# Pacing of the expert-row gathers and of PSUM tile requests in the layer-0 shared expert

A Trainium2 kernel in Tile, reviewed for correctness before it was run.

## The reference

~~~python
import numpy as np
import jax
import jax.numpy as jnp
def _softmax(x, axis=-1):
    return jax.nn.softmax(x, axis=axis)
def _gelu(x):
    return jax.nn.gelu(x, approximate=True)
def _silu(x):
    return jax.nn.silu(x)
def _sigmoid(x):
    return jax.nn.sigmoid(x)
def _layernorm(x, axis=-1, eps=1e-05):
    m = jnp.mean(x, axis=axis, keepdims=True)
    v = jnp.var(x, axis=axis, keepdims=True)
    return (x - m) / jnp.sqrt(v + eps)
def _scatter_add(tgt, idx, src, axis=0):
    return tgt.at[idx].add(src)
def _segment_sum(src, seg, n):
    return jax.ops.segment_sum(src, seg, n)
kernel_name = 'mk_seq_postln_d2_jaxref_r8_3eb1c5'
def setup_inputs(seed: int=0):
    np.random.seed(seed)
    _w = jnp.asarray
    def _L0_attn_setup():
        import jax, jax.numpy as jnp
        import numpy as np
        EPS = 1e-06
        def _rmsnorm(x, scale):
            var = jnp.mean(jnp.square(x), axis=-1, keepdims=True)
            return x * jax.lax.rsqrt(var + EPS) * scale
        key = jax.random.key(seed)
        ks = jax.random.split(key, 6)
        B, S, D, H, Dh = (2, 256, 128, 16, 64)
        x = jax.random.normal(ks[0], (B, S, D), dtype=jnp.float32)
        norm_scale = jnp.ones((D,), dtype=jnp.float32)
        wq = jax.random.normal(ks[1], (D, H, Dh), dtype=jnp.float32) / np.sqrt(D)
        wk = jax.random.normal(ks[2], (D, H, Dh), dtype=jnp.float32) / np.sqrt(D)
        wv = jax.random.normal(ks[3], (D, H, Dh), dtype=jnp.float32) / np.sqrt(D)
        w_out = jax.random.normal(ks[4], (H, Dh, D), dtype=jnp.float32) / np.sqrt(H * Dh)
        b_out = jnp.zeros((D,), dtype=jnp.float32)
        return {'x': x, 'norm_scale': norm_scale, 'wq': wq, 'wk': wk, 'wv': wv, 'w_out': w_out, 'b_out': b_out}
    _L0_attn_in = _L0_attn_setup()
    def _L0_ffn_setup():
        import jax, jax.numpy as jnp
        import numpy as np
        D = 128
        H = 256
        E = 8
        TOP_K = 2
        N_SHARED = 1
        B, S = (2, 128)
        key = jax.random.key(seed)
        ks = jax.random.split(key, 12)
        sc = 0.02
        return {'hidden': jax.random.normal(ks[0], (B, S, D), jnp.float32), 'router_w': jax.random.normal(ks[1], (D, E), jnp.float32) * sc, 'router_b': jnp.zeros((E,), jnp.float32), 'sw1': jax.random.normal(ks[2], (D, H), jnp.float32) * sc, 'sb1': jnp.zeros((H,), jnp.float32), 'sw2': jax.random.normal(ks[3], (H, D), jnp.float32) * sc, 'sb2': jnp.zeros((D,), jnp.float32), 'rw1': jax.random.normal(ks[4], (E, D, H), jnp.float32) * sc, 'rb1': jnp.zeros((E, H), jnp.float32), 'rw2': jax.random.normal(ks[5], (E, H, D), jnp.float32) * sc, 'rb2': jnp.zeros((E, D), jnp.float32)}
    _L0_ffn_in = _L0_ffn_setup()
    def _L1_attn_setup():
        import jax, jax.numpy as jnp
        import numpy as np
        N_HEADS = 16
        SCALE = 8.0
        key = jax.random.key(seed)
        k1, k2, k3, k4 = jax.random.split(key, 4)
        b, n, d_model, inner = (8, 256, 128, 128)
        x = jax.random.normal(k1, (b, n, d_model), dtype=jnp.float32)
        Wqkv = jax.random.normal(k2, (3 * inner, d_model), dtype=jnp.float32) * (1.0 / np.sqrt(d_model))
        Wproj = jax.random.normal(k3, (d_model, inner), dtype=jnp.float32) * (1.0 / np.sqrt(inner))
        bproj = jax.random.normal(k4, (d_model,), dtype=jnp.float32) * 0.01
        return {'x': x, 'Wqkv': Wqkv, 'Wproj': Wproj, 'bproj': bproj}
    _L1_attn_in = _L1_attn_setup()
    def _L1_ffn_setup():
        import jax, jax.numpy as jnp
        import numpy as np
        B, S, D, E, K = (4, 256, 128, 8, 2)
        H = 4 * D
        key = jax.random.key(seed)
        k0, k1, k2, k3 = jax.random.split(key, 4)
        x = jax.random.normal(k0, (B, S, D), dtype=jnp.float32)
        router_w = jax.random.normal(k1, (E, D), dtype=jnp.float32) * 0.02
        w1 = jax.random.normal(k2, (E, H, D), dtype=jnp.float32) * 0.02
        w2 = jax.random.normal(k3, (E, D, H), dtype=jnp.float32) * 0.02
        return {'x': x, 'router_w': router_w, 'w1': w1, 'w2': w2}
    _L1_ffn_in = _L1_ffn_setup()
    _d = {'L0_attn_x': _L0_attn_in['x'], 'L0_attn_norm_scale': _L0_attn_in['norm_scale'], 'L0_attn_wq': _L0_attn_in['wq'], 'L0_attn_wk': _L0_attn_in['wk'], 'L0_attn_wv': _L0_attn_in['wv'], 'L0_attn_w_out': _L0_attn_in['w_out'], 'L0_attn_b_out': _L0_attn_in['b_out'], 'L0_ffn_router_w': _L0_ffn_in['router_w'], 'L0_ffn_router_b': _L0_ffn_in['router_b'], 'L0_ffn_sw1': _L0_ffn_in['sw1'], 'L0_ffn_sb1': _L0_ffn_in['sb1'], 'L0_ffn_sw2': _L0_ffn_in['sw2'], 'L0_ffn_sb2': _L0_ffn_in['sb2'], 'L0_ffn_rw1': _L0_ffn_in['rw1'], 'L0_ffn_rb1': _L0_ffn_in['rb1'], 'L0_ffn_rw2': _L0_ffn_in['rw2'], 'L0_ffn_rb2': _L0_ffn_in['rb2'], 'L1_attn_Wqkv': _L1_attn_in['Wqkv'], 'L1_attn_Wproj': _L1_attn_in['Wproj'], 'L1_attn_bproj': _L1_attn_in['bproj'], 'L1_ffn_router_w': _L1_ffn_in['router_w'], 'L1_ffn_w1': _L1_ffn_in['w1'], 'L1_ffn_w2': _L1_ffn_in['w2']}
    _x0 = _d['L0_attn_x']
    _d['L0_attn_x'] = jax.random.normal(jax.random.fold_in(jax.random.key(seed), 1), (16, 256, 128), dtype=_x0.dtype)
    del _x0
    return _d
def reference(L0_attn_x, L0_attn_norm_scale, L0_attn_wq, L0_attn_wk, L0_attn_wv, L0_attn_w_out, L0_attn_b_out, L0_ffn_router_w, L0_ffn_router_b, L0_ffn_sw1, L0_ffn_sb1, L0_ffn_sw2, L0_ffn_sb2, L0_ffn_rw1, L0_ffn_rb1, L0_ffn_rw2, L0_ffn_rb2, L1_attn_Wqkv, L1_attn_Wproj, L1_attn_bproj, L1_ffn_router_w, L1_ffn_w1, L1_ffn_w2):
    def _L0_attn_ref(x, norm_scale, wq, wk, wv, w_out, b_out):
        import jax, jax.numpy as jnp
        import numpy as np
        EPS = 1e-06
        def _rmsnorm(x, scale):
            var = jnp.mean(jnp.square(x), axis=-1, keepdims=True)
            return x * jax.lax.rsqrt(var + EPS) * scale
        dtype = x.dtype
        softmax_dtype = jnp.float32
        h = _rmsnorm(x, norm_scale)
        q = jnp.einsum('bsd,dhe->bshe', h, wq)
        k = jnp.einsum('bsd,dhe->bshe', h, wk)
        v = jnp.einsum('bsd,dhe->bshe', h, wv)
        head_dim = q.shape[-1]
        scale = head_dim ** (-0.5)
        q = (q * scale).astype(softmax_dtype)
        kf = k.astype(softmax_dtype)
        weights = jnp.einsum('bqhd,bkhd->bhqk', q, kf)
        weights = jax.nn.softmax(weights, axis=-1).astype(dtype)
        new_vals = jnp.einsum('bhqk,bkhd->bqhd', weights, v).astype(dtype)
        out = jnp.einsum('bqhe,hed->bqd', new_vals, w_out) + b_out
        return out
    def _L0_ffn_ref(hidden, router_w, router_b, sw1, sb1, sw2, sb2, rw1, rb1, rw2, rb2):
        import jax, jax.numpy as jnp
        import numpy as np
        D = 128
        H = 256
        E = 8
        TOP_K = 2
        N_SHARED = 1
        B, S = (2, 128)
        b, s, d = hidden.shape
        T = b * s
        flat = hidden.reshape(T, d)
        router_logits = flat @ router_w + router_b
        router_probs = jax.nn.softmax(router_logits, axis=-1)
        topk_probs, topk_idx = jax.lax.top_k(router_probs, TOP_K)
        weights = jnp.zeros_like(router_probs).at[jnp.arange(T)[:, None], topk_idx].add(topk_probs)
        sh = jax.nn.gelu(flat @ sw1 + sb1, approximate=False)
        shared_out = (sh @ sw2 + sb2) / N_SHARED
        h1 = jax.nn.gelu(jnp.einsum('td,edh->teh', flat, rw1) + rb1[None], approximate=False)
        expert_out = jnp.einsum('teh,ehd->ted', h1, rw2) + rb2[None]
        mixed = jnp.einsum('ted,te->td', expert_out, weights)
        return (shared_out + mixed).reshape(b, s, d)
    def _L1_attn_ref(x, Wqkv, Wproj, bproj):
        import jax, jax.numpy as jnp
        import numpy as np
        N_HEADS = 16
        SCALE = 8.0
        b, n, _ = x.shape
        qkv = jnp.einsum('bnm,fm->bnf', x, Wqkv)
        qkv = qkv.reshape(b, n, N_HEADS, -1)
        dh = qkv.shape[3] // 3
        q, k, v = (qkv[..., :dh], qkv[..., dh:2 * dh], qkv[..., 2 * dh:])
        scores = jnp.einsum('bnhd,bngd->bnhg', q, k) / SCALE
        attn = jax.nn.softmax(scores, axis=-1)
        out = jnp.einsum('bnhg,bngd->bnhd', attn, v)
        out = out.reshape(b, n, -1)
        return jnp.einsum('bni,mi->bnm', out, Wproj) + bproj
    def _L1_ffn_ref(x, router_w, w1, w2):
        import jax, jax.numpy as jnp
        import numpy as np
        B, S, D, E, K = (4, 256, 128, 8, 2)
        H = 4 * D
        b, s, d = x.shape
        e = router_w.shape[0]
        logits = jnp.einsum('bsd,ed->bse', x, router_w)
        probs = jax.nn.softmax(logits, axis=-1)
        topk_vals, topk_idx = jax.lax.top_k(probs, K)
        x_flat = x.reshape(b * s, d)
        vals = topk_vals.reshape(b * s, K)
        idx = topk_idx.reshape(b * s, K)
        out = jnp.zeros_like(x_flat)
        for eid in range(e):
            w = jnp.sum(jnp.where(idx == eid, vals, jnp.zeros((), x.dtype)), axis=-1)
            h = jax.nn.gelu(x_flat @ w1[eid].T, approximate=False)
            y = h @ w2[eid].T
            out = out + w[:, None] * y
        return out.reshape(b, s, d)
    x = L0_attn_x
    x = _layernorm(x + _L0_attn_ref(x, L0_attn_norm_scale, L0_attn_wq, L0_attn_wk, L0_attn_wv, L0_attn_w_out, L0_attn_b_out), axis=-1)
    x = _layernorm(x + _L0_ffn_ref(x, L0_ffn_router_w, L0_ffn_router_b, L0_ffn_sw1, L0_ffn_sb1, L0_ffn_sw2, L0_ffn_sb2, L0_ffn_rw1, L0_ffn_rb1, L0_ffn_rw2, L0_ffn_rb2), axis=-1)
    x = _layernorm(x + _L1_attn_ref(x, L1_attn_Wqkv, L1_attn_Wproj, L1_attn_bproj), axis=-1)
    x = _layernorm(x + _L1_ffn_ref(x, L1_ffn_router_w, L1_ffn_w1, L1_ffn_w2), axis=-1)
    return x
_drawn_inputs = setup_inputs
def setup_inputs(seed=0):
    import zlib
    import numpy as np
    out = dict(_drawn_inputs(seed))
    spreads = {'L0_attn_norm_scale': (1.0, 0.2),
     'L0_attn_b_out': (0.0, 0.1),
     'L0_ffn_router_b': (0.0, 0.631),
     'L0_ffn_sb1': (0.0, 0.51),
     'L0_ffn_sb2': (0.0, 0.1),
     'L0_ffn_rb1': (0.0, 0.8),
     'L0_ffn_rb2': (0.0, 0.34)}
    factors = {'L0_ffn_rw1': 6.506,
     'L0_ffn_rw2': 5.839,
     'L1_attn_bproj': 5.695,
     'L1_ffn_router_w': 5.284,
     'L1_ffn_w1': 4.695,
     'L1_ffn_w2': 4.652}
    for name, (base, spread) in spreads.items():
        noise = np.random.default_rng([zlib.crc32(name.encode()), seed]).standard_normal(out[name].shape)
        drawn = base * np.exp(spread * noise) if base else spread * noise
        out[name] = jnp.asarray(drawn.astype(out[name].dtype))
    for name, factor in factors.items():
        out[name] = (out[name] * factor).astype(out[name].dtype)
    return out
~~~

## The kernel before

This version deadlocked:

~~~text
DeadlockException: Deadlock detected!
Tile wa_4199 (needed by I-4200, InstDMACopy from kernel.py::820) is waiting for a slot of tag 'wa' (without tag= or offset=, a tile's tag is its name) of pool 'sb' (bufs=4); all of that tag's slots are held by wa_4054, wa_4066, wa_4078, wa_4090.
Tile pv4_0_2_3993 (needed by I-3994, InstMatmult from kernel.py::383) is waiting for a slot of tag 'm' of pool 'ps_m' (bufs=2); all of that tag's slots are held by po0_3980, py1_3963.
If the tiles on a line above must be live at the same time, raise bufs= for their tag or give some of them another tag.
  line 1384, in kernel: with tile.TileContext(nc) as tc:
~~~

Parts that the change does not touch are left out, as marked.

~~~python
from contextlib import ExitStack
import concourse.bass as bass
import concourse.tile as tile
from concourse import mybir
from concourse.bass import ts
from concourse.masks import make_identity
from concourse._compat import with_exitstack
FP = mybir.dt.float32
AF = mybir.ActivationFunctionType
ALU = mybir.AluOpType
AX = mybir.AxisListType
PSUM = bass.MemoryType.PSUM
P = 128
D = 128
NTOK = 16 * 256
GT = 512
NG = NTOK // GT
NC = GT // P
NE = 8
NE0 = 9
HC0 = 2
HC1 = 4
NP = 8
DH = 64
NH1, DH1 = 16, 8
LAST = NG - 1
PARTS = [(g, 0, NC) for g in range(LAST)] + [(LAST, 0, NC // 2)]
WAVES = (((0,), (1, 2), (3, 4), (5, 6, 7)), ((0, 1, 2, 3, 4), (5, 6, 7)))
# ... lines 29 to 53 left out
):
    nc = tc.nc
    def grouped(ap, g):
        return ap[ts(g, GT), :].rearrange("(b p c) d -> p b (c d)", b=2, p=P)
    const = ctx.enter_context(tc.tile_pool(name="const", bufs=1))
    sb = ctx.enter_context(tc.tile_pool(name="sb", bufs=2))
    sm = ctx.enter_context(tc.tile_pool(name="sm", bufs=2))
    ps_s = ctx.enter_context(tc.tile_pool(name="ps_s", bufs=2, space=PSUM))
    ps_t = ctx.enter_context(tc.tile_pool(name="ps_t", bufs=2, space=PSUM))
    ps_m = ctx.enter_context(tc.tile_pool(name="ps_m", bufs=2, space=PSUM))
    xg = []
    for g in range(NG):
        xg.append(const.tile([P, NC, D], FP, tag=f"x{g}", name=f"x{g}"))
    def load_x(g):
        nc.sync.dma_start(out=xg[g].rearrange("p (b c) d -> p b (c d)", b=2), in_=grouped(x, g))
    def loaded(name, shape, src):
        t = const.tile(shape, FP, tag=name, name=name)
# ... lines 71 to 93 left out
    ident = const.tile([P, P], FP, tag="ident", name="ident")
    make_identity(nc, ident)
    mhalf = const.tile([P, NC], FP, tag="mhalf", name="mhalf")
    nc.gpsimd.memset(mhalf, -0.5)
    falling = const.tile([P, NE], FP, tag="falling", name="falling")
    nc.gpsimd.iota(falling, pattern=[[-1, NE]], base=NE, channel_multiplier=0, allow_small_or_imprecise_dtypes=True)
    earlier = const.tile([P, P], FP, tag="earlier", name="earlier")
# ... lines 101 to 104 left out
    ones = const.tile([P, P], FP, tag="ones", name="ones")
    nc.gpsimd.memset(ones, 1.0)
    CS = [[sum(PARTS[i][2] for i in w) for w in ws] for ws in WAVES]
    NTS = [[2 * c + 7 for c in cs] for cs in CS]
    CM, NTM = max(map(max, CS)), max(map(max, NTS))
    nc.gpsimd.tensor_tensor(earlier, earlier, ones, ALU.subtract)
    going = const.tile([P, NE, CM], FP, tag="going", name="going")
    nc.gpsimd.memset(going, 1.0)
    nc.gpsimd.memset(going[:, :, 0:1], 0.0)
    both = const.tile([P, NE, CM], FP, tag="both", name="both")
    nc.gpsimd.memset(both, 0.0)
    upto = const.tile([P, NE, NE], FP, tag="upto", name="upto")
# ... lines 117 to 119 left out
    count = const.tile([P, NTM], FP, tag="count", name="count")
    nc.gpsimd.iota(count, pattern=[[1, NTM]], base=0, channel_multiplier=0, allow_small_or_imprecise_dtypes=True)
    count128 = const.tile([P, CM], FP, tag="count128", name="count128")
    nc.gpsimd.iota(count128, pattern=[[P, CM]], base=0, channel_multiplier=0, allow_small_or_imprecise_dtypes=True)
    clear = const.tile([P, D], FP, tag="clear", name="clear")
    nc.gpsimd.memset(clear, 0.0)
    apart = const.tile([P, 1], FP, tag="apart", name="apart")
# ... lines 127 to 133 left out
    INF = float("inf")
    KEYS = {
# ... lines 136 to 171 left out
    PACE = [0.4] * 16
    BY_TIME = {}
    now = [0]
    COPY = 0.0
    SUMS = 0.0
    FAVOUR = 0.0
    SWITCH, SWITCH_BACK = 0.4, 0.0
    clk = {"PE": 0.0, "DVE": 0.0, "ACT": 0.0, "POOL": 0.0, "SP": 0.0}
    table = ["exp"]
    ends = {"t": [0.0] * 2, "m": [0.0] * 2, "s": [0.0] * 2}
    end = {}
    SETUP = {"PE": 0.05, "DVE": 0.03, "ACT": 0.03, "POOL": 0.03, "SP": 0.0}
# ... lines 184 to 197 left out
    def opened(tag):
        ends[tag].append(INF)
        return tag, len(ends[tag]) - 1
    def closed(place, at):
        ends[place[0]][place[1]] = at
# ... lines 203 to 208 left out
    EITHER = ("DVE", "ACT")
# ... lines 210 to 220 left out
    class Strand:
        def __init__(self, steps, key):
            self.steps, self.key = steps, key
            running.append(self)
            self.due = next(steps, None)
            running.pop()
        def start(self):
# ... lines 228 to 233 left out
            for need in self.due[2:]:
                if need == "gelu":
                    at = max(at, clk["ACT"] + (SWITCH if table[0] != "gelu" else -0.9))
                elif need == "exp":
                    at = max(at, clk["ACT"] + SWITCH_BACK) if table[0] != "exp" else at
# ... lines 239 to 246 left out
    def begin(steps, key):
        st = Strand(steps, key)
        if st.due is not None:
            strands.append(st)
    def everything():
        while strands:
            best = min(strands, key=lambda st: (st.start() + st.key[0], st.key))
            assert best.start() < INF
            running.append(best)
            best.due = next(best.steps, None)
            running.pop()
            if best.due is None:
                strands.remove(best)
    DENSE = len(WAVES[0])
    held = []
    def taken(name, most=1):
        yield (lambda: INF if held.count(name) >= most else 0.0), None
        held.append(name)
    class Ring:
        def __init__(self, tag, bufs):
            self.tag, self.bufs, self.next, self.done = tag, bufs, 0, {}
        def free(self):
            i = self.next - self.bufs
            return 0.0 if i < 0 else self.done.get(i, INF)
        def tile(self, shape, name):
            self.next += 1
            return sb.tile(shape, FP, tag=self.tag, name=name, bufs=self.bufs), self.next - 1
    def powered(var, scale, eps, tag, at):
        n = var.shape[1]
        v = sm.tile([P, n], FP, tag=f"{tag}_v", name=f"{tag}_v", bufs=1 if tag == "ln0" else 2)
        nc.vector.tensor_scalar(v, var, scale, eps, ALU.mult, ALU.add)
        at = work("DVE", 0.2, at)
        yield at, "POOL"
        r = sm.tile([P, n], FP, tag=f"{tag}_r", name=f"{tag}_r", bufs=1 if tag == "ln0" else 2)
        nc.gpsimd.tensor_tensor(r, v, mhalf[:, 0:n], ALU.pow)
        return r, work("POOL", 1.1, at)
    def normed(y, o, tag, at):
        n = y.shape[1]
        yield at, "DVE"
        st = sm.tile([P, n, 6], FP, tag=f"{tag}_st", name=f"{tag}_st", bufs=1 if tag == "ln0" else 2)
        mv = sm.tile([P, n, 2], FP, tag=f"{tag}_mv", name=f"{tag}_mv", bufs=1 if tag == "ln0" else 2)
# ... lines 288 to 300 left out
        nb = sm.tile([P, n], FP, tag=f"{tag}_nb", name=f"{tag}_nb", bufs=1 if tag == "ln0" else 2)
        nc.gpsimd.tensor_tensor(nb, mv[:, :, 0], r, ALU.mult)
        nc.gpsimd.tensor_scalar(nb, nb, -1.0, 1.0, ALU.mult, ALU.mult)
        at = work("POOL", 0.5, at)
        for c in range(n):
            nc.scalar.activation(o[:, c, :], y[:, c, :], AF.Identity, bias=nb[:, c : c + 1], scale=r[:, c : c + 1])
        return work("ACT", 0.35 * n, at)
    def across(src, ring, at):
        yield (lambda: max(at, ring.free())), "PE", "t"
        n = src.shape[1]
        s, i = ring.tile([P, n * P], ring.tag)
        t = ps_t.tile([P, n * P], FP, tag="t", name="t_x")
# ... lines 313 to 322 left out
    LAG = 4
    UNITS = [(g, p, b) for g in range(LAST) for p in range(NP) for b in range(2)]
# ... lines 325 to 327 left out
    def after(*names):
        return lambda: max(end.get(n, INF) for n in names)
    def normalised(g):
        yield from taken("y1")
        yield 0.0, "ACT"
        ss = sm.tile([P, NC], FP, tag="ss", name=f"ss{g}")
        xn = sb.tile([P, NC, D], FP, tag="y1", name=f"xn{g}", bufs=1)
# ... lines 335 to 344 left out
        else:
            for c in range(NC):
                nc.scalar.activation(xn[:, c, :], xg[g][:, c, :], AF.Identity, scale=r[:, c : c + 1])
            at = work("ACT", 1.4, at)
        nc.gpsimd.tensor_tensor(xg[g], xg[g], bout_s.unsqueeze(1).to_broadcast([P, NC, D]), ALU.add)
        work("POOL", 1.3, at, one=1.3)
        yield at, "PE", "t"
        t = ps_t.tile([P, GT], FP, tag="t", name="t_h")
# ... lines 353 to 357 left out
        hT[g] = sb.tile([P, GT], FP, tag="hT", name=f"hT{g}")
# ... lines 359 to 365 left out
    def projected(g, p, w, name, to):
        yield after(("h", g)), "PE", "m"
        pq = ps_m.tile([P, GT], FP, tag="m", name=f"p{name}{g}_{p}")
        nc.tensor.matmul(pq, w[:, ts(p, P)], hT[g], start=True, stop=True)
        to[g, p] = sb.tile([P, GT], FP, tag=f"{name}T", name=f"{name}T{g}_{p}")
        begin(copy_out(opened("m"), to[g, p], pq, work("PE", 0.86), name, g, p), key("copy qk"))
    def projected2(p, b):
        yield after(("h", LAST)), "PE", "m"
        pq = ps_m.tile([P, 2, 256], FP, tag="m", name=f"pqk{p}_{b}")
        for i, w in enumerate((wq_s, wk_s)):
            nc.tensor.matmul(pq[:, i], w[:, ts(p, P)], hT[LAST][:, ts(b, 256)], start=True, stop=True)
        to = sb.tile([P, 2, 256], FP, tag="kT" if p % 2 else "qT", name=f"qkT{p}_{b}")
        qT[LAST, p, b], kT[LAST, p, b] = to[:, 0], to[:, 1]
        begin(copy_out(opened("m"), to, pq, work("PE", 0.86), "qk", p, b), key("copy qk"))
    def values(g, half, c):
        yield after(("h", g)), "PE", "m"
        pv = ps_m.tile([P, 512], FP, tag="m", name=f"pv{g}_{half}_{c}")
        nc.tensor.matmul(pv, hT[g][:, ts(c, P)], wv_s[:, ts(half, 512)], start=True, stop=True)
        vs[g, half, c] = sb.tile([P, 512], FP, tag="v", name=f"v{g}_{half}_{c}", bufs=9)
        begin(copy_out(opened("m"), vs[g, half, c], pv, work("PE", 0.86), "v", g, half, c), key("copy v"))
    def softmax(u, place, at):
        yield at, "DVE"
        nm[u] = sm.tile([P, 4], FP, tag="nm", name=f"nm{u}", bufs=4)
# ... lines 389 to 392 left out
        pr[u] = sb.tile([P, 4, 256], FP, tag="pr", name=f"pr{u}", bufs=LAG + 2)
        su[u] = sm.tile([P, 4], FP, tag="su", name=f"su{u}", bufs=4)
# ... lines 395 to 405 left out
        rs = sm.tile([P, 4], FP, tag="rs", name=f"rs{u}", bufs=4)
        nc.vector.reciprocal(rs, su[u])
        at = work("DVE", 0.2, at)
        yield at, "POOL"
        for i in range(4):
            nc.gpsimd.tensor_scalar(pr[u][:, i, :], pr[u][:, i, :], rs[:, i : i + 1], 1.0, ALU.mult, ALU.mult)
        end["p", u] = work("POOL", 1.85, at, one=0.46)
    def scores(u):
        g, p, b = UNITS[u]
# ... lines 415 to 420 left out
        sc[u] = ps_s.tile([P, 2, 2, 256], FP, tag="s", name=f"s{u}")
        for qc in range(2):
            for j in range(2):
                part = slice(j * DH, (j + 1) * DH)
                nc.tensor.matmul(
                    sc[u][:, j, qc, :],
                    q[part, ts(qc, P)],
                    k[part, :],
                    start=True,
                    stop=True,
                )
        begin(softmax(u, opened("s"), work("PE", 1.1)), key("softmax"))
    def turn(u):
        pT[u] = []
        for j in range(2):
            yield after(("p", u)), "PE", "t"
            t = ps_t.tile([P, 2, 256], FP, tag="t", name=f"t{u}_{j}")
# ... lines 438 to 440 left out
            s = sb.tile([P, 2, 256], FP, tag="pT", name=f"pT{u}_{j}", bufs=4)
            begin(copy_out(opened("t"), s, t, work("PE", 0.44), "t", u, j), key("copy p"))
            pT[u].append(s)
    def attended(u):
        units = [UNITS[u], UNITS[u + 1]]
# ... lines 446 to 449 left out
        oT[name[1:]] = sb.tile([P, 2, 256], FP, tag="oT", name="oT%d_%d" % (u // 16, u % 16), bufs=6)
        po = ps_m.tile([P, 2, 256], FP, tag="m", name=f"po{u}")
# ... lines 452 to 463 left out
    def project(g, half):
# ... lines 465 to 467 left out
        py = ps_m.tile([P, NC, D], FP, tag="m", name=f"py{g}_{half}")
# ... lines 469 to 473 left out
        if half == 0:
            ya[g] = sb.tile([P, NC, D], FP, tag="ya", name=f"ya{g}", bufs=1)
# ... lines 476 to 482 left out
    def project2(b):
        yield after(*(("o", LAST, p, b) for p in range(0, NP, 2)), *([("x", LAST - 1)] if b == 0 else [])), "PE", "m"
        py = ps_m.tile([P, 2, D], FP, tag="m", name=f"py{LAST}_{b}")
# ... lines 486 to 495 left out
    def summed2(b, place, py, at):
        yield at, "DVE"
        x = xg[LAST][:, 2 * b : 2 * b + 2, :]
        y = sb.tile([P, 2, D], FP, tag="ya", name=f"ya{LAST}_{b}", bufs=1)
# ... lines 500 to 502 left out
    def attention0():
# ... lines 504 to 508 left out
        N = len(UNITS) // 2
# ... lines 510 to 558 left out
    def logits(xT, rw, rb, lg, at):
        yield at, "PE", "m"
        n = lg.shape[1]
        pl = ps_m.tile([P, n, NE], FP, tag="m", name="pl")
# ... lines 563 to 571 left out
    def small(shape, name, dt=FP, bufs=1):
        return sm.tile(shape, dt, tag=f"r_{name}", name=f"r_{name}", bufs=bufs)
    def tagged(r, name, dt=FP):
        return (f"{name}0", dt, 2) if r.layer == 0 else (f"{name}1_{r.wave}", dt, 1)
    SCRATCH = max(48 * CM + 16, 56 * max(CS[0]) + 120)
    def chosen(r, lg, layer, C, at):
        scratch = small([P, SCRATCH], "scratch")
        def cut(start, *shape):
# ... lines 580 to 582 left out
            t = scratch[:, start : start + size]
            return t.rearrange("p (a b) -> p a b", b=shape[1]) if len(shape) == 2 else t
        r.cut = cut
        K = C * NE
# ... lines 587 to 618 left out
    def route(r, lg, layer, C, NT, at):
# ... lines 620 to 632 left out
        pc = ps_m.tile([P, K + NE], FP, tag="m", name="pc")
# ... lines 634 to 663 left out
        nc.vector.tensor_tensor(pm, first, tot.unsqueeze(1).to_broadcast(wide), ALU.mult)
        pos = small([P, 2, C], "pos")
        nc.vector.tensor_reduce(pos, pm, AX.X, ALU.add)
        r.pos = small([P, 2, C], *tagged(r, "pi", I32))
        nc.vector.tensor_copy(r.pos, pos)
        r.at = at = work("DVE", 2.3, at)
        begin(send(r), key("w send", w))
# ... lines 671 to 682 left out
        if layer == 0:
# ... lines 684 to 695 left out
            r.w = small([P, C, NE0], "w0", FP, 2)
            nc.gpsimd.memset(r.w[:, :, NE:NE0], 1.0)
            nc.vector.tensor_tensor(r.w[:, :, 0:NE], m.rearrange("p e c -> p c e"), pb, ALU.mult)
            r.weighed = work("DVE", 1.8, at)
    def chunks_of(r):
        return [(g, c0 + c) for g, c0, n in (PARTS[i] for i in WAVES[r.layer][r.wave]) for c in range(n)]
    def place_of(r, part):
        ws = WAVES[r.layer][r.wave]
        return sum(PARTS[i][2] for i in ws[: ws.index(part)])
    def send(r):
        layer, w = r.layer, r.wave
        key = f"send{layer}_{w}"
        for c, (g, cc) in enumerate(chunks_of(r)):
            for k in range(2):
                yield r.at, "POOL"
                nc.gpsimd.memset(apart, 0.0)
                i = nc.gpsimd.indirect_dma_start(
                    out=rows[layer][w][:, :],
                    out_offset=bass.IndirectOffsetOnAxis(ap=r.pos[:, k, c : c + 1], axis=0),
                    in_=xg[g][:, cc, :],
                    in_offset=None,
                )
                tc.declare_no_dep(i.ins, group=key, reason="no two of them write the same row")
                tc.add_to_no_dep_group(key, i.ins)
                at = work("POOL", 1.25, r.at)
        r.sent = at + 2.5
    def tokens(part):
        g, c0, n = PARTS[part]
        return xg[g][:, c0 : c0 + n]
    def gathered(r, part, at):
        layer, w = r.layer, r.wave
        x, n, c0 = tokens(part), PARTS[part][2], place_of(r, part)
        stage(f"w gathered {layer}", w, part)
        yield from taken("y")
        ys = {}
        for c in range(n):
            for k in range(2):
                yield at, "POOL"
                y = sb.tile([P, D], FP, tag="y", name="y", bufs=4)
                nc.gpsimd.indirect_dma_start(
                    out=y,
                    out_offset=None,
                    in_=outs[layer][w][:, :],
                    in_offset=bass.IndirectOffsetOnAxis(ap=r.pos[:, k, c0 + c : c0 + c + 1], axis=0),
                )
                ys[c, k] = y, work("POOL", 1.23, at) + 3.0
        for c in range(n):
            got = max(ys[c, 0][1], ys[c, 1][1])
            yield got, "DVE"
            for k in range(2):
                gate = r.gate[:, k, c0 + c : c0 + c + 1]
                nc.vector.scalar_tensor_tensor(x[:, c], ys[c, k][0], gate, x[:, c], ALU.mult, ALU.add)
            at = work("DVE", 0.74, got, ports=True)
        held.remove("y")
        stage("w normed", w, part)
        return at
    QT = 4
    urgent = []
    LISTS = {
        "xq": Ring("xq", 2),
        "xT": Ring("xqT", 2),
        "wa": Ring("wa", 4),
        "wb": Ring("wb", 4),
        "h": Ring("h", 5),
        "y": Ring("yq", 2),
    }
    def lists(r):
        layer, w = r.layer, r.wave
        yields = layer == 1 and w == 0
        if not yields:
            urgent.append(w)
        yield (lambda: INF if "lists" in held or (yields and urgent) else 0.0), None
        held.append("lists")
        if not yields:
            urgent.remove(w)
        rings = LISTS
        hidden = (HC0, HC1)[layer] * P
        nh = hidden // P
        w1, w2 = (w1_0, w2_0) if layer == 0 else (w1_1, w2_1)
        w1 = w1.rearrange("e d h -> (e d) h")
        w2 = w2.rearrange("e h d -> (e h) d")
        NT = NTS[layer][w]
        starts = list(range(0, NT, QT))
        number = [min(NT, t0 + QT) - t0 for t0 in starts]
        N = len(starts)
        xqs, was, wbs, hs, xTs = {}, {}, {}, {}, {}
        gelued = {}
        downs = [0]
        XQ, XT, WA, WB, H, Y = (rings[n] for n in ("xq", "xT", "wa", "wb", "h", "y"))
# ... lines 785 to 792 left out
        def second(e):
            return w2[bass.ds(e * hidden, hidden), :].rearrange("(c p) d -> p c d", p=P)
        def loads_rows():
            for i in range(N):
                t0, n = starts[i], number[i]
                yield (lambda: INF if i > 0 and (i, 0) not in was else max(r.sent, XQ.free())), "SP"
                free = XQ.free()
                t, k = XQ.tile([P, QT, D], "xq")
# ... lines 801 to 805 left out
        def loads_first():
            for i in range(N):
                if yields and i > 0 and urgent:
                    yield (lambda: INF if downs[0] < i else 0.0), None
                    held.remove("lists")
                    yield (lambda: INF if urgent or "lists" in held else 0.0), None
                    held.append("lists")
                for q in range(number[i]):
                    ring = WB if q % 2 and layer == 0 else WA
# ... lines 815 to 817 left out
                    wa, k = ring.tile([P, 4, P], "wa")
                    if layer == 0:
# ... lines 820 to 822 left out
                        wa = wa[:, 0:2]
                    nc.sync.dma_start(out=wa.rearrange("p c h -> p (c h)"), in_=w1[bass.ds(e * P, P), :])
                    was[i, q] = wa, k, moved(131072 * (1 + layer), r.listed, free, us=0.45 + 0.4 * layer)
        def loads_second():
            for i in range(N):
                for q in range(number[i]):
                    yield (lambda: INF if (i, q) not in was else WB.free()), "SP"
                    free = WB.free()
                    wb, k = WB.tile([P, 4, P], "wb")
                    nc.sync.dma_start(out=wb, in_=second(expert_of(starts[i] + q)))
                    wbs[i, q] = wb, k, moved(262144, free, us=0.85)
        def turns():
            for i in range(N):
                n = number[i]
                yield (lambda: max(xqs[i][2], XT.free()) if i in xqs else INF), "PE", "t"
                xq, k, at = xqs[i]
                free = XT.free()
                xT, kT = XT.tile([P, QT, P], "xqT")
                px = ps_t.tile([P, QT, P], FP, tag="t", name="px")
# ... lines 842 to 847 left out
        per = 4 // nh
        def gelu(i, qs, place, ph, h, at):
            yield max(at, r.weighed if layer == 0 else 0.0), "ACT", "gelu"
            if layer == 1:
                nc.scalar.activation(h[:, 0], ph[:, 0], AF.Gelu)
                done = function(0.62, "gelu", at)
            else:
                for q in qs:
                    for c in range(nh):
                        b = r.bias[:, starts[i] + q, c : c + 1]
                        nc.scalar.activation(h[:, q - qs[0], c, :], ph[:, q - qs[0], c, :], AF.Gelu, bias=b)
                done = function(0.36 * nh * len(qs), "gelu", at, r.weighed)
            closed(place, done)
            for q in qs:
                gelued[i, q] = done
        def firsts():
            for i in range(N):
                n = number[i]
                for q0 in range(0, n, per):
                    qs = range(q0, min(n, q0 + per))
                    yield (
                        lambda: INF
                        if i not in xTs or any((i, q) not in was for q in qs)
                        else max(xTs[i][2], H.free(), *(was[i, q][2] for q in qs))
                    ), "PE", "m"
                    place, free = opened("m"), H.free()
                    ph = ps_m.tile([P, per, nh, P], FP, tag="m", name="ph")
                    h, k = H.tile([P, per, nh, P], "h")
                    for q in qs:
                        for c in range(nh):
                            nc.tensor.matmul(
                                ph[:, q - q0, c, :], was[i, q][0][:, c, :], xTs[i][0][:, q, :], start=True, stop=True
                            )
                    at = work("PE", 0.224 * nh * len(qs), xTs[i][2], free, *(was[i, q][2] for q in qs))
                    for q in qs:
                        hs[i, q] = h[:, q - q0], k
                        if layer:
                            WA.done[was[i, q][1]] = at
                    begin(gelu(i, qs, place, ph, h, at), key("w gelu", w))
                XT.done[xTs[i][1]] = at
        def seconds():
            for i in range(N):
                n = number[i]
                yield (
                    lambda: max(max(wbs[i, q][2] if (i, q) in wbs else INF, gelued.get((i, q), INF)) for q in range(n))
                ), "PE", "m"
                po = ps_m.tile([P, QT, D], FP, tag="m", name="po_e")
# ... lines 895 to 906 left out
        def stored(i, place, po, at):
# ... lines 908 to 910 left out
            y, k = Y.tile([P, QT, D], "yq")
            at = closed(place, copied(y[:, 0:n, :], po[:, 0:n, :], at, free))
            yield at, "SP"
            nc.sync.dma_start(
                out=outs[layer][w][t0 * P : (t0 + n) * P, :].rearrange("(t p) d -> p t d", p=P),
                in_=y[:, 0:n, :],
            )
            Y.done[k] = r.stored[i] = moved(n * 65536, at, row=512)
        yield (lambda: r.listed), None
        begin(loads_first(), key("w loads", w))
        begin(loads_rows(), key("w loads", w))
        if layer:
            begin(loads_second(), key("w loads", w))
        begin(turns(), key(f"w turns {layer}", w))
        begin(firsts(), key(f"w firsts {layer}", w))
        begin(seconds(), key(f"w seconds {layer}", w))
        yield (lambda: 0.0 if len(r.stored) == N else INF), None
        return max(r.stored.values())
    def shared(x, r, xT, c0):
        n = x.shape[1]
        urgent.append(r.wave)
        stage("w shared", r.wave)
        yield from taken("lists")
        urgent.remove(r.wave)
        yield r.weighed, "PE", "t"
        pw = ps_t.tile([NE0, n * P], FP, tag="t", name="pw")
        for c in range(n):
            nc.tensor.transpose(pw[:, ts(c, P)], r.w[:, c0 + c, :], ident)
        place, at = opened("t"), work("PE", 0.12 * n, r.weighed)
        yield at, EITHER
        wT, kw = LISTS["xT"].tile([NE0, n * P], "wT")
        closed(place, copied(wT, pw, at))
        hs = []
        yield 0.0, "PE", "m", "gelu"
        for c in range(HC0):
            free = ends["m"][-2]
            place = opened("m")
            ph = ps_m.tile([P, n * P], FP, tag="m", name="ph0")
            nc.tensor.matmul(ph, w1_0s[:, ts(c, P)], xT, start=True, stop=True)
            at = work("PE", 0.215 * n, free if free < INF else 0.0)
            h, k = LISTS["h"].tile([P, n * P], "h0")
            LISTS["h"].done[k] = 0.0
            nc.scalar.activation(h, ph, AF.Gelu, bias=b1_0s[:, NE, c : c + 1])
            at = closed(place, function(0.3 + 0.11 * n, "gelu", at))
            hs.append(h)
        yield at, "PE", "m"
        po = ps_m.tile([P, n, D], FP, tag="m", name="po0")
        for t in range(n):
            nc.tensor.matmul(po[:, t, :], wT[:, ts(t, P)], b2_0s, start=True, stop=False)
            for c in range(HC0):
                nc.tensor.matmul(po[:, t, :], hs[c][:, ts(t, P)], w2_0s[:, c, :], start=False, stop=(c == HC0 - 1))
        place, at = opened("m"), work("PE", 0.75 * n, at)
        LISTS["xT"].done[kw] = 0.0
        held.remove("lists")
        yield (lambda: max(at, r.sent)), "DVE"
        nc.vector.tensor_tensor(x, po, x, ALU.add)
        closed(place, work("DVE", 0.2 + 0.14 * n, at, r.sent))
    xT0_ring, xT_ring = Ring("xT0", 2), Ring("xT", 3)
    xT0_half = Ring("xT0_half", 1)
    qkv_ring, sc_ring, prod_ring, o_ring = Ring("qkv", 4), Ring("sc", 4), Ring("prod", 3), Ring("o1", 2)
    HALF = NH1 // 2
    def chunk1(w, c, o, qv, kv, at, sums):
        q3 = qv[:, 0].rearrange("p (h d) -> p h d", d=DH1)
        k3 = qv[:, 1].rearrange("p (g d) -> p g d", d=DH1)
        v3 = qv[:, 2].rearrange("p (d g) -> p d g", g=NH1)
        sums_at, place = [], None
        for j in range(2):
            yield (lambda: max(at, prod_ring.free(), sc_ring.free() if j == 0 else 0.0)), "DVE"
            if j == 0:
                sc1, ks = sc_ring.tile([P, NH1, NH1], "sc")
                if "over" in end and clk["PE"] + SUMS < max(clk["DVE"], at) and ends["s"][-2] < clk["PE"] + 1.0:
                    ps = ps_s.tile([P, NH1, NH1], FP, tag="s", name="s1")
                    place = opened("s")
            full = [P, HALF, NH1, DH1]
            m, km = prod_ring.tile(full, "qk_prod")
# ... lines 986 to 1002 left out
            prod_ring.done[km] = work("PE", 1.8, at)
            sums_at.append(prod_ring.done[km])
        if sums_at:
            at = max(sums_at)
        yield at, "DVE"
        mx = sm.tile([P, NH1], FP, tag="c_mx", name="c_mx", bufs=4)
# ... lines 1009 to 1011 left out
        if place is None:
            yield at, ("POOL", "DVE")
            e, us = ("POOL", 0.6) if max(clk["POOL"], at) <= max(clk["DVE"], at) + FAVOUR else ("DVE", 0.4)
            (nc.gpsimd if e == "POOL" else nc.vector).tensor_tensor(
                sc1, sc1, mx.unsqueeze(2).to_broadcast(wide), ALU.subtract
            )
            at = work("POOL", us, at, one=us) if e == "POOL" else work("DVE", us, at, ports=True)
        else:
            yield at, "DVE"
# ... lines 1021 to 1026 left out
        rs = sm.tile([P, NH1], FP, tag="c_rs", name="c_rs", bufs=4)
# ... lines 1028 to 1039 left out
        for j in range(2):
            yield (lambda: max(at, prod_ring.free())), ("POOL", "DVE")
            e, us = "POOL", 2.35
            if max(clk["DVE"], at) + 1.25 + FAVOUR < max(clk["POOL"], at) + 2.35:
                e, us = "DVE", 1.25
            full = [P, HALF, DH1, NH1]
            m, km = prod_ring.tile(full, "av_prod")
            (nc.gpsimd if e == "POOL" else nc.vector).tensor_tensor(
                m,
                sc1[:, ts(j, HALF)].unsqueeze(2).to_broadcast(full),
                v3.unsqueeze(1).to_broadcast(full),
                ALU.mult,
            )
            at2 = work("POOL", us, at, one=us) if e == "POOL" else work("DVE", us, at, ports=True)
            begin(heads(j, m, km, at2), key("w sums", w))
        yield (lambda: max(mine.values()) if len(mine) == 3 else INF), "DVE"
        sc_ring.done[ks] = 0.0
        qkv_ring.done[kv] = 0.0
# ... lines 1058 to 1060 left out
    def attention1(x, w, at):
# ... lines 1062 to 1064 left out
        o, ko = o_ring.tile([P, n, D], "o1")
        xT, kx, at = yield from across(x, xT_ring, at)
        yield at, "POOL"
        nc.gpsimd.tensor_tensor(x, x, bproj_s.unsqueeze(1).to_broadcast([P, n, D]), ALU.add)
        work("POOL", 0.1 + 0.3 * n, at, one=0.1 + 0.3 * n)
        def qkv(c, place, pq, o, qv, kv, at):
            yield at, EITHER
# ... lines 1072 to 1074 left out
        for c in range(n):
            yield (lambda: max(at, qkv_ring.free())), "PE", "m"
            qv, kv = qkv_ring.tile([P, 3, D], "qkv")
            pq = ps_m.tile([P, 3, D], FP, tag="m", name="pqkv")
            nc.tensor.matmul(pq, xT[:, ts(c, P)], wqkv_s, start=True, stop=True)
            begin(qkv(c, opened("m"), pq, o, qv, kv, work("PE", 0.66, at)), key("w qkv", w))
        xT_ring.done[kx] = 0.0
        yield (lambda: max(sums.values()) if len(sums) == n else INF), None
        oT1, kx, at = yield from across(o, xT_ring, max(sums.values()))
        o_ring.done[ko] = 0.0
# ... lines 1085 to 1087 left out
        py = ps_m.tile([P, n, D], FP, tag="m", name="py1")
# ... lines 1089 to 1093 left out
        y = sb.tile([P, n, D], FP, tag="y1", name="y1", bufs=1)
# ... lines 1095 to 1099 left out
    def routing(layer, w):
        r = Routing()
        r.layer, r.wave = layer, w
        r.sent = r.listed = r.weighed = INF
        r.stored = {}
        return r
    lg1, ready1, numbered = {}, {}, {}
    def wave(w):
        parts, C = WAVES[0][w], CS[0][w]
        yield from taken("front")
        lg = sm.tile([P, C, NE], FP, tag="lg0", name="lg0")
        r = routing(0, w)
        xTs, numbers = {}, []
        for i in parts:
            g, c0, n = PARTS[i]
            name = ("x", g) if g < LAST else ("x", g, 0)
            yield after(name), "PE"
            ring = xT0_ring if n == NC else xT0_half
            xTs[i], kx, at = yield from across(tokens(i), ring, end[name])
            numbers.append((ring, kx))
            c = place_of(r, i)
            at = yield from logits(xTs[i], rw0_s, rb0_s, lg[:, c : c + n, :], at)
# ... lines 1122 to 1130 left out
        for i in parts:
            begin(middle(r, i), key("w gathered 0", w, i))
        yield (lambda: 0.0 if all(i in ready1 for i in parts) else INF), None
        held.remove("routed0")
    def middle(r, part):
        at = yield from gathered(r, part, max(r.stored.values()))
        x = tokens(part)
        yield from taken("n0")
        at = yield from normed(x, x, "n0", at)
        held.remove("n0")
        at = yield from attention1(x, r.wave, at)
        xT, kx, at = yield from across(x, xT_ring, at)
        r1 = routed1[[part in ws for ws in WAVES[1]].index(True)]
        c, n = place_of(r1, part), x.shape[1]
        at = yield from logits(xT, rw1_s, None, lg1[r1.wave][:, c : c + n, :], at)
        xT_ring.done[kx] = 0.0
        ready1[part] = at
    def wave1(r):
        w, parts = r.wave, WAVES[1][r.wave]
        yield (lambda: max(ready1.get(i, INF) for i in parts)), None
        at = max(ready1[i] for i in parts)
        yield from taken("route")
# ... lines 1153 to 1155 left out
        for i in parts:
            begin(last(r, i), key("w gathered 1", w, i))
    def last(r, part):
        g, c0, n = PARTS[part]
        at = yield from gathered(r, part, max(r.stored.values()))
        yield from taken("y1")
        y = sb.tile([P, n, D], FP, tag="y1", name="ye", bufs=1)
        at = yield from normed(tokens(part), y, "n1", at)
        held.remove("y1")
        yield at, "SP"
        b = c0 // 2
        nc.sync.dma_start(
            out=grouped(out, g)[:, b : b + n // 2], in_=y.rearrange("p (b c) d -> p b (c d)", b=n // 2)
# ... lines 1169 to 1171 left out
    for i in range(len(WAVES[1])):
        routed1.append(routing(1, i))
        lg1[i] = sm.tile([P, CS[1][i], NE], FP, tag=f"lg1_{i}", name=f"lg1_{i}", bufs=1)
    there = {}
    used = {}
    ORDER = [tuple(range(NE)) + (NE,), (4, 5, 6, 7, 0, 1, 2, 3)]
    heads_of = (wq_s, wk_s, wv_s, wout_s.rearrange("p c d -> p (c d)"))
    def resident(layer):
        for e in ORDER[layer]:
# ... lines 1181 to 1190 left out
            elif e >= 4:
                yield after("over"), "SP"
                at = 0.0
                t = sb.tile([P, 2, 4, P], FP, tag="pr", name="wd", bufs=LAG + 2)
                w1, w2 = t[:, 0], t[:, 1]
            else:
                before = (2 * e, 2 * e + 1)
                yield (lambda: max(used.get(k, INF) for k in before)), "SP"
                at = max(used[k] for k in before)
                t = heads_of[e].rearrange("p (c d) -> p c d", d=P)
# ... lines 1201 to 1205 left out
    class Turns:
# ... lines 1207 to 1209 left out
        def free(self):
            i = self.next - len(self.order)
            return 0.0 if i < 0 else self.done.get(i, INF)
        def tile(self, shape, name):
            tag = self.order[self.next % len(self.order)]
            self.next += 1
            return sb.tile(shape, FP, tag=tag, name=name, bufs=self.bufs[tag]), self.next - 1
    HS = Turns([("oT", 6), ("qT", 2), ("kT", 2), ("pT", 4)])
    w = DENSE
    def gates(r, lg, layer, b, at):
# ... lines 1220 to 1227 left out
        if layer == 0:
            nc.gpsimd.memset(r.w[:, :, NE:NE0], 1.0)
            yield at + 0.3, "PE", "t"
            pw = ps_t.tile([NE0, 256], FP, tag="t", name="pw")
# ... lines 1232 to 1235 left out
            if "wT" not in used:
                used["wT"] = sb.tile([NE0, 256], FP, tag="hT", name="d_wT")
            r.wT = used["wT"]
            r.turned = closed(place, copied(r.wT, pw, at))
    def dense(layer, b, r, x, xT, at):
        nh = (HC0, HC1)[layer]
        done, hs = {}, {}
        def gelu(e, j, place, ph, h, at):
            yield at, "ACT", "gelu"
            if layer == 0:
                for c in range(2):
                    nc.scalar.activation(h[:, c], ph[:, c], AF.Gelu, bias=b1_0s[:, e, c : c + 1])
                at = function(0.9, "gelu", at)
            else:
                nc.scalar.activation(h, ph, AF.Gelu)
                at = function(0.62, "gelu", at)
            hs[e, j] = *hs[e, j], closed(place, at)
        def firsts():
            for e in ORDER[layer]:
                for j in range(nh // 2):
                    yield (lambda: max(at, HS.free(), there[layer, e][2] if (layer, e) in there else INF)), "PE", "s"
                    w1, _, got = there[layer, e]
                    place, free = opened("s"), HS.free()
                    ph = ps_s.tile([P, 2, 256], FP, tag="s", name="ph_d")
                    h, k = HS.tile([P, 2, 256], "h_d")
                    hs[e, j] = h, k
                    for c in range(2):
                        nc.tensor.matmul(ph[:, c, :], w1[:, 2 * j + c, :], xT, start=True, stop=True)
                    begin(gelu(e, j, place, ph, h, work("PE", 0.88, at, free, got)), key("d gelu", w, b))
        def seconds():
            for e in ORDER[layer]:
                ready = lambda: max(hs[e, j][2] if len(hs.get((e, j), ())) == 3 else INF for j in range(nh // 2))
                yield (lambda: max(ready(), r.weighed, r.turned if e == NE else 0.0)), "PE", "m"
                at = ready()
                po = ps_m.tile([P, 2, D], FP, tag="m", name="po_d")
# ... lines 1271 to 1296 left out
        begin(seconds(), key("d seconds", w, b))
        yield (lambda: max(done.values()) if len(done) == len(ORDER[layer]) else INF), None
        return max(done.values())
    def sequence(b=1):
# ... lines 1301 to 1303 left out
        for layer in range(2):
            stage("d route", w, b)
            lg = sm.tile([P, 2, NE], FP, tag="d_lg", name="d_lg")
            at2 = yield from logits(xT, *((rw0_s, rb0_s) if layer == 0 else (rw1_s, None)), lg, at)
            r = routing(layer, w)
            r.turned = INF
            begin(gates(r, lg, layer, b, at2), key("d route", w, b))
            if layer == 0:
# ... lines 1312 to 1322 left out
        y = sb.tile([P, 2, D], FP, tag="y1", name="ye", bufs=1)
# ... lines 1324 to 1329 left out
    begin(attention0(), key("heads"))
    begin(resident(0), key("d loads", w))
    begin(resident(1), key("d loads", w))
    begin(sequence(), key("d normed", w))
    for i in range(len(WAVES[0])):
        begin(wave(i), key("w shared", i))
    for r in routed1:
# ... lines 1337 to 1339 left out
def kernel(**inputs):
# ... lines 1341 to 1376 left out
    for name, v in arrays.items():
        v = np.ascontiguousarray(v)
        given[f"in_{name}_dram"] = v
        args.append(
            nc.dram_tensor(f"in_{name}_dram", v.shape, mybir.dt.from_np(v.dtype), kind="ExternalInput").ap()
        )
    args.append(nc.dram_tensor("out_dram", (NTOK, D), FP, kind="ExternalOutput").ap())
# ... lines 1384 to 1388 left out
~~~

## The change

The kernel emits its instructions from many cooperating strands, each of which announces the slot it needs before it takes it. The change moves the row gathers of `gathered` into their own strand, which runs at most two chunks ahead of the vector-engine adds, so the four `y` buffers are never asked for early. It also makes the shared expert announce its need of an `m` PSUM slot once per hidden chunk, so that every matmul tile is admitted under the same rule.

~~~diff
--- before.py
+++ after.py
@@ -726,27 +726,31 @@
         layer, w = r.layer, r.wave
         x, n, c0 = tokens(part), PARTS[part][2], place_of(r, part)
         stage(f"w gathered {layer}", w, part)
         yield from taken("y")
-        ys = {}
+        ys, done = {}, []
+        AHEAD = 2
+        def loads(at):
+            for c in range(n):
+                for k in range(2):
+                    yield (lambda: at if c < AHEAD else max(at, done[c - AHEAD]) if len(done) > c - AHEAD else INF), "POOL"
+                    y = sb.tile([P, D], FP, tag="y", name="y", bufs=2 * AHEAD)
+                    nc.gpsimd.indirect_dma_start(
+                        out=y,
+                        out_offset=None,
+                        in_=outs[layer][w][:, :],
+                        in_offset=bass.IndirectOffsetOnAxis(ap=r.pos[:, k, c0 + c : c0 + c + 1], axis=0),
+                    )
+                    ys[c, k] = y, work("POOL", 1.23, at) + 3.0
+        begin(loads(at), key(f"w gathered {layer}", w, part))
         for c in range(n):
-            for k in range(2):
-                yield at, "POOL"
-                y = sb.tile([P, D], FP, tag="y", name="y", bufs=4)
-                nc.gpsimd.indirect_dma_start(
-                    out=y,
-                    out_offset=None,
-                    in_=outs[layer][w][:, :],
-                    in_offset=bass.IndirectOffsetOnAxis(ap=r.pos[:, k, c0 + c : c0 + c + 1], axis=0),
-                )
-                ys[c, k] = y, work("POOL", 1.23, at) + 3.0
-        for c in range(n):
+            yield (lambda: max(ys[c, 0][1], ys[c, 1][1]) if (c, 1) in ys else INF), "DVE"
             got = max(ys[c, 0][1], ys[c, 1][1])
-            yield got, "DVE"
             for k in range(2):
                 gate = r.gate[:, k, c0 + c : c0 + c + 1]
                 nc.vector.scalar_tensor_tensor(x[:, c], ys[c, k][0], gate, x[:, c], ALU.mult, ALU.add)
             at = work("DVE", 0.74, got, ports=True)
+            done.append(at)
         held.remove("y")
         stage("w normed", w, part)
         return at
     QT = 4
@@ -940,10 +944,10 @@
         yield at, EITHER
         wT, kw = LISTS["xT"].tile([NE0, n * P], "wT")
         closed(place, copied(wT, pw, at))
         hs = []
-        yield 0.0, "PE", "m", "gelu"
         for c in range(HC0):
+            yield 0.0, "PE", "m", "gelu"
             free = ends["m"][-2]
             place = opened("m")
             ph = ps_m.tile([P, n * P], FP, tag="m", name="ph0")
             nc.tensor.matmul(ph, w1_0s[:, ts(c, P)], xT, start=True, stop=True)
~~~

## The check

The check is the build for the chip, then a run in the instruction-level simulator with its race detector on. The run must end, and the outputs must be finite and agree with the reference within bounds. The ways it can end:

A. it passes
B. a data race: two accesses to the same memory (SBUF, PSUM or DRAM) that nothing orders, a PSUM bank conflict among them
C. a semaphore race: a wait that different increments can meet, or an increment or clear that is not ordered with a wait and can change what the wait sees
D. deadlock or hang: instructions wait on each other for ever, whether the build finds the cycle, the simulator stops, or the run times out
E. NaN or inf turns up in an output or on the way
F. wrong values: finite, but they differ from the reference by more than the check allows
G. a read of memory that was never written or still holds another tile's data, or an access out of bounds
H. the build refuses the kernel: no space, an operand or instruction that the hardware rules do not allow, or a check of the builder such as low-precision accumulation
I. the chip stops the program with an error

## The review, before the run

**What deadlocked before.** The ids in the message fit the old `shared`. `po0_3980` is followed by 4 × (1 + `HC0`) = 12 matmuls, ids 3981 to 3992, and `pv4_0_2` is 3993.

The admission rule for "m" appears to test `ends["m"][-2]`. The old code opened two `ph0` tiles after one yield. With `py1` open the list became [py1 open, ph0 closed, ph0 closed]. `po0` and then `pv4` each saw a closed entry at -2, although `py1` and `po0` held both slots. `firsts` also needs "m", so `wa` could not drain either.

**"m" after the change.** `yield 0.0, "PE", "m", "gelu"` now stands inside `for c in range(HC0)`. Each `ph0` opens one tile after one test, and its GELU closes it in the same step. If tile k-2 must be closed before tile k opens, at most two are live. Program order is then a valid schedule for this tag. In the code shown, `projected`, `values`, `logits`, `qkv`, `firsts`, `seconds` and `po0` all yield "m" once per tile. `pc`, `po` and `py1` have their yields in lines left out.

**New suspension inside `shared`.** Other strands can run between the two hidden chunks.
- `h0` is marked done at once (`LISTS["h"].done[k] = 0.0`) although `po0` reads it later. The strand still holds "lists", and no other `lists` or `shared` can use that ring until `held.remove("lists")`, which follows the `po0` matmuls.
- A wave-1 `lists` that gave way has passed `downs[0] < i`. Its chunk i has no `was`, so its row loads, turns and firsts stay quiet.
- `wT` is protected in the same way.
- Waiting for `ends["m"][-2]` should not close a cycle. The evacuations of `py1`, `po_e`, `pv` and `pq` do not appear to need "lists". `po0` waits for `r.sent`, which `send` sets from POOL work alone.

**`y` tiles.** There are 2·`AHEAD` = 4 slots. For n = 4, chunks 0 and 1 take four. Chunk 2 waits for `len(done) > 0`, and chunk 3 for `len(done) > 1`. `done.append(at)` follows both `scalar_tensor_tensor` reads of a chunk, so the fifth tile is written after the first pair's readers in program order. For n = 2 no wait arises.

The old form emitted all eight gathers before the first reader, so this ordering is strictly safer. `taken("y")` is held until the last chunk has been consumed, which requires `(n-1, 1) in ys`, so the loader has finished by then.

**Closures.** `loads` has its own `c`, `k` and parameter `at`. The outer `at = work("DVE", ...)` does not change the loader's value. Each lambda is evaluated while its generator is suspended, so `c` is current. `key` is not shadowed in `gathered`, as it is in `send`. The key name and its arguments match existing uses.

**Data order.** The gathers are emitted after every `r.stored`, so Tile sees the DRAM writes before the reads. The reuse of a `y` slot between a DMA write and a vector read is Tile's to order. Offsets, shapes, gates and the accumulation into `x[:, c]` are unchanged.

**Space and numerics.** The `y` tag keeps four `[P, D]` slots, and no tile or PSUM bank is added. `NTS = 2c + 7` covers the worst padding over eight experts. Arithmetic is untouched.

**Least trust.** The remaining doubt is the rest of the schedule. The old build stopped early, so later admissions were not proven by it: the `attention0` tags `v`, `qT` and `hT`, the dense tail's `Turns`, and the lines left out. A second unguarded tile there could deadlock again. The simulator also never ran the old version, which leaves some room for a value or race fault.

A 0.73, B 0.03, C 0.01, D 0.13, E 0.02, F 0.04, G 0.02, H 0.02, I 0.00

Forecast: A

## The result

The version passed the check.

## Why

**What the earlier try settles.** The old version stopped with `pv4_0_2_3993` waiting for tag 'm', whose two slots were held by `po0_3980` and `py1_3963`. In code order `py1` comes first, then `po0`, then `pv4`. `po0` takes 4 × (1 + `HC0`) = 12 matmuls, ids 3981 to 3992, so its vector add can only come after `pv4`. The waiter therefore stands between `po0` and the instruction that frees it.

The other line of the message follows from this one. `wa_4054` was created after 3993. `firsts` makes its `ph` tile only once the weight tile is in `was`, so that tile comes after `pv4` in the order of tag 'm'. The matmuls that would free the `wa` slots were stuck behind `pv4`.

**How three tiles were admitted.** `ends["m"]` starts with two closed entries, and `free = ends["m"][-2]` reads the one before last. The rule inside `Strand.start` is left out; that it tests this same entry is an inference, and so is it that both `ph0` tiles came after `py1` and that no reader of `py1` was emitted before `pv4`. Two `ph0` tiles after one yield give [`py1` open, `ph0` closed, `ph0` closed]. `po0` then sees a closed entry, and so does `pv4`. That makes three live tiles on two slots, exactly the set in the message.

**What keeps the tag right now.** `yield 0.0, "PE", "m", "gelu"` is inside `for c in range(HC0)`, so each `ph0` passes one test. With `py1` open, the second `ph0` now waits until `py1` is closed. If every taker of the tag passes this test once per tile, tile k opens only after tile k-2 is closed, so at most two are live in code order. Moving that yield back out of the loop restores the old count.

**The new pause.** Between hidden chunks other strands may run while `h0` is already marked done. `shared` keeps "lists" until `held.remove("lists")`, which follows the `po0` matmuls, so no other user of the rings `LISTS["h"]` and `LISTS["xT"]` starts in between. Releasing "lists" earlier would let a later `h` tile come before `po0`'s matmuls.

**The gathers.** The tag has `bufs=2 * AHEAD` = 4 slots. Chunks 0 and 1 fill them, and chunk 2 waits for `len(done) > c - AHEAD`, that is, one finished chunk. `done.append(at)` stands after both readers, so every reuse follows its reads in code. Without that append, a part with n = 4 would leave the loader at `INF`, its consumer at `INF` too, and in the end `assert best.start() < INF` would fail. Holding "y" until the last chunk is consumed keeps two parts from sharing the slots.

**Data.** Offsets, gates and the sum into `x[:, c]` are unchanged. The gathers still start from `max(r.stored.values())`, after the row stores were emitted.

**Not settled.** No run has only one of the two edits. No `y` tile appears in the old message, so nothing shows that the gathers took part in that deadlock; the pacing may be only a safeguard. The message also does not say what kept the readers of `py1` and `po0` from being scheduled ahead of `pv4`. That every left-out taker of "m" announces itself is supported by the pass, not by a line shown.

## On a chip

No run on a chip is shown. The Trainium skill's page "DMA: Bandwidth & Descriptors" says a DMA that reads what an earlier DMA wrote is safe only after a wait on that DMA's full completion increment; here the gathers from `outs` depend on the waits Tile places after the stores, and the simulator's race detector accepted them. The delays written into the pacing, such as `work("POOL", 1.23, at) + 3.0`, are estimates, and the pass says nothing of how fast the schedule runs on hardware.

## The review in hindsight

The forecast was right. The deciding step was to count matmul ids from `po0_3980` to 3992 and then replay `ends["m"]` through the old `shared`, which reproduced the holders and the waiter of the message. That turned the moved yield from a plausible edit into one that removes the observed state.

The review then checked what the moved yield newly allows, other strands running while `h0` is already marked done, and closed it with the position of `held.remove("lists")`. The sentence "Waiting for `ends["m"][-2]` should not close a cycle" leaned on evacuations in left-out lines, and the review marked it with "do not appear". The 0.13 it left on a deadlock matched that.

One point could have been stated: the old message names no `y` tile, so the gather half of the change was not tied to the failure. The review called the new order "strictly safer" and did not draw that distinction. It does not affect the forecast.

## What to carry to other kernels

Where generated code admits tiles to a tag by testing an older tile's state, check that every tile request has its own test, above all inside loops. One test followed by two requests shifts the window, and the overrun can show later at an unrelated tile. When a deadlock message lists several tags, use the ids to put waiters, holders and releasing instructions in code order, and find which line only follows from another. When a strand gains a new pause, check which locks it holds there and which buffers it has already marked free.
